# Node-type one-hot columns of the gathered row table stored as packed bf16, with a shorter row and a bf16 matmul doing the per-edge transposition

A Trainium2 kernel in raw Bass, reviewed for correctness before it was run.

## The reference

~~~python
import numpy as np
import jax
import jax.numpy as jnp
def _softmax(x, axis=-1):
    return jax.nn.softmax(x, axis=axis)
def _gelu(x):
    return jax.nn.gelu(x, approximate=True)
def _silu(x):
    return jax.nn.silu(x)
def _sigmoid(x):
    return jax.nn.sigmoid(x)
def _layernorm(x, axis=-1, eps=1e-05):
    m = jnp.mean(x, axis=axis, keepdims=True)
    v = jnp.var(x, axis=axis, keepdims=True)
    return (x - m) / jnp.sqrt(v + eps)
def _scatter_add(tgt, idx, src, axis=0):
    return tgt.at[idx].add(src)
def _segment_sum(src, seg, n):
    return jax.ops.segment_sum(src, seg, n)
kernel_name = 'mk_gnn_preln_d2_gnn_r32_1fde11'
def setup_inputs(seed: int=0):
    np.random.seed(seed)
    _w = jnp.asarray
    def _rec_inputs():
        import jax
        import jax.numpy as jnp
        _gk = jax.random.key(seed)
        x = -8.776e-05 + 1 * jax.random.normal(jax.random.fold_in(_gk, 1), (50000, 128), jnp.float32)
        src = jax.random.randint(jax.random.fold_in(_gk, 2), (25000,), 0, 50000, jnp.int32)
        dst = jax.random.randint(jax.random.fold_in(_gk, 3), (25000,), 0, 50000, jnp.int32)
        _o = jnp.argsort(dst, stable=True)
        src = src[_o]
        dst = dst[_o]
        edge_type_4 = jax.random.randint(jax.random.fold_in(_gk, 13), (25000,), 0, 4, jnp.int32)
        node_type_3 = jax.random.randint(jax.random.fold_in(_gk, 14), (50000,), 0, 3, jnp.int32)
        return (x, src, dst, edge_type_4, node_type_3)
    x, src, dst, edge_type_4, node_type_3 = _rec_inputs()
    def _L0_gnn_setup():
        import jax, jax.numpy as jnp
        import numpy as np
        import math
        N, E, D, T, R, H = (1250, 20000, 128, 3, 4, 8)
        DK = D // H
        def _hgt_forward(node_inp, node_type, edge_index, edge_type, Wk, bk, Wq, bq, Wv, bv, Wa, ba, rel_pri, rel_att, rel_msg, skip, ln_g, ln_b):
            n = node_inp.shape[0]
            out_dim = Wk.shape[2]
            n_heads, d_k = (rel_att.shape[1], rel_att.shape[2])
            sqrt_dk = math.sqrt(d_k)
            rng = jnp.arange(n)
            def type_proj(W, b):
                all_t = jnp.einsum('ni,tio->tno', node_inp, W) + b[:, None, :]
                return all_t[node_type, rng]
            k = type_proj(Wk, bk)
            q = type_proj(Wq, bq)
            v = type_proj(Wv, bv)
            src, dst = (edge_index[0], edge_index[1])
            q_e = q[dst].reshape(-1, n_heads, d_k)
            k_e = k[src].reshape(-1, n_heads, d_k)
            v_e = v[src].reshape(-1, n_heads, d_k)
            k_rot = jnp.zeros_like(k_e)
            msg = jnp.zeros_like(v_e)
            n_rel = rel_att.shape[0]
            for r in range(n_rel):
                m = (edge_type == r)[:, None, None]
                k_rot = k_rot + jnp.where(m, jnp.einsum('ehd,hdf->ehf', k_e, rel_att[r]), 0.0)
                msg = msg + jnp.where(m, jnp.einsum('ehd,hdf->ehf', v_e, rel_msg[r]), 0.0)
            att = (q_e * k_rot).sum(-1) * rel_pri[edge_type] / sqrt_dk
            seg_max = jax.ops.segment_max(att, dst, num_segments=n)
            seg_max = jnp.where(jnp.isfinite(seg_max), seg_max, 0.0)
            ex = jnp.exp(att - seg_max[dst])
            denom = jax.ops.segment_sum(ex, dst, num_segments=n)[dst] + 1e-16
            alpha = ex / denom
            out_e = (msg * alpha[:, :, None]).reshape(-1, out_dim)
            aggr = jax.ops.segment_sum(out_e, dst, num_segments=n)
            h = jax.nn.gelu(aggr, approximate=False)
            trans_all = jnp.einsum('no,top->tnp', h, Wa) + ba[:, None, :]
            trans = trans_all[node_type, rng]
            a = jax.nn.sigmoid(skip)[node_type][:, None]
            res = trans * a + node_inp * (1.0 - a)
            mu = res.mean(-1, keepdims=True)
            var = ((res - mu) ** 2).mean(-1, keepdims=True)
            normed = (res - mu) * jax.lax.rsqrt(var + 1e-05)
            return normed * ln_g[node_type] + ln_b[node_type]
        key = jax.random.key(seed)
        ks = jax.random.split(key, 16)
        glorot = lambda k, shape, fan: jax.random.normal(k, shape, jnp.float32) * math.sqrt(2.0 / fan)
        inp = {'node_inp': jax.random.normal(ks[0], (N, D), jnp.float32), 'node_type': jax.random.randint(ks[1], (N,), 0, T), 'edge_index': jax.random.randint(ks[2], (2, E), 0, N), 'edge_type': jax.random.randint(ks[3], (E,), 0, R), 'Wk': glorot(ks[4], (T, D, D), 2 * D), 'bk': jnp.zeros((T, D), jnp.float32), 'Wq': glorot(ks[5], (T, D, D), 2 * D), 'bq': jnp.zeros((T, D), jnp.float32), 'Wv': glorot(ks[6], (T, D, D), 2 * D), 'bv': jnp.zeros((T, D), jnp.float32), 'Wa': glorot(ks[7], (T, D, D), 2 * D), 'ba': jnp.zeros((T, D), jnp.float32), 'rel_pri': jnp.ones((R, H), jnp.float32), 'rel_att': glorot(ks[8], (R, H, DK, DK), 2 * DK), 'rel_msg': glorot(ks[9], (R, H, DK, DK), 2 * DK), 'skip': jnp.ones((T,), jnp.float32), 'ln_g': jnp.ones((T, D), jnp.float32), 'ln_b': jnp.zeros((T, D), jnp.float32)}
        return inp
    _L0_gnn_all = _L0_gnn_setup()
    _L0_gnn_in = {k: v for k, v in _L0_gnn_all.items() if k in ('Wk', 'bk', 'Wq', 'bq', 'Wv', 'bv', 'Wa', 'ba', 'rel_pri', 'rel_att', 'rel_msg', 'skip', 'ln_g', 'ln_b')}
    del _L0_gnn_all
    def _L1_gnn_setup():
        import jax, jax.numpy as jnp
        import numpy as np
        N_NODES = 3125
        N_EDGES = 50000
        IN_FEATS = 128
        N_HIDDEN = 128
        def _graph_conv(h, src, dst, W, b):
            n = h.shape[0]
            ones = jnp.ones(src.shape[0], dtype=h.dtype)
            out_deg = jnp.clip(jax.ops.segment_sum(ones, src, num_segments=n), 1.0)
            in_deg = jnp.clip(jax.ops.segment_sum(ones, dst, num_segments=n), 1.0)
            h = h * jax.lax.rsqrt(out_deg)[:, None]
            agg = jax.ops.segment_sum(h[src], dst, num_segments=n)
            agg = agg * jax.lax.rsqrt(in_deg)[:, None]
            return jax.nn.relu(agg @ W + b)
        key = jax.random.key(seed)
        ks = jax.random.split(key, 8)
        features = jax.random.normal(ks[0], (N_NODES, IN_FEATS), dtype=jnp.float32)
        src = jax.random.randint(ks[1], (N_EDGES,), 0, N_NODES, dtype=jnp.int64)
        dst = jax.random.randint(ks[2], (N_EDGES,), 0, N_NODES, dtype=jnp.int64)
        W1 = jax.random.normal(ks[3], (IN_FEATS, N_HIDDEN), dtype=jnp.float32) / np.sqrt(IN_FEATS)
        b1 = jnp.zeros((N_HIDDEN,), dtype=jnp.float32)
        W2 = jax.random.normal(ks[4], (N_HIDDEN, N_HIDDEN), dtype=jnp.float32) / np.sqrt(N_HIDDEN)
        b2 = jnp.zeros((N_HIDDEN,), dtype=jnp.float32)
        return {'features': features, 'W1': W1, 'b1': b1, 'W2': W2, 'b2': b2, 'src': src, 'dst': dst}
    _L1_gnn_all = _L1_gnn_setup()
    _L1_gnn_in = {k: v for k, v in _L1_gnn_all.items() if k in ('W1', 'b1', 'W2', 'b2')}
    del _L1_gnn_all
    return {'x': x, 'src': src, 'dst': dst, 'edge_type_4': edge_type_4, 'node_type_3': node_type_3, 'L0_gnn_Wk': _L0_gnn_in['Wk'], 'L0_gnn_bk': _L0_gnn_in['bk'], 'L0_gnn_Wq': _L0_gnn_in['Wq'], 'L0_gnn_bq': _L0_gnn_in['bq'], 'L0_gnn_Wv': _L0_gnn_in['Wv'], 'L0_gnn_bv': _L0_gnn_in['bv'], 'L0_gnn_Wa': _L0_gnn_in['Wa'], 'L0_gnn_ba': _L0_gnn_in['ba'], 'L0_gnn_rel_pri': _L0_gnn_in['rel_pri'], 'L0_gnn_rel_att': _L0_gnn_in['rel_att'], 'L0_gnn_rel_msg': _L0_gnn_in['rel_msg'], 'L0_gnn_skip': _L0_gnn_in['skip'], 'L0_gnn_ln_g': _L0_gnn_in['ln_g'], 'L0_gnn_ln_b': _L0_gnn_in['ln_b'], 'L1_gnn_W1': _L1_gnn_in['W1'], 'L1_gnn_b1': _L1_gnn_in['b1'], 'L1_gnn_W2': _L1_gnn_in['W2'], 'L1_gnn_b2': _L1_gnn_in['b2']}
def reference(x, src, dst, edge_type_4, node_type_3, L0_gnn_Wk, L0_gnn_bk, L0_gnn_Wq, L0_gnn_bq, L0_gnn_Wv, L0_gnn_bv, L0_gnn_Wa, L0_gnn_ba, L0_gnn_rel_pri, L0_gnn_rel_att, L0_gnn_rel_msg, L0_gnn_skip, L0_gnn_ln_g, L0_gnn_ln_b, L1_gnn_W1, L1_gnn_b1, L1_gnn_W2, L1_gnn_b2):
    import jax
    import jax.numpy as jnp
    def _L0_gnn_ref(node_inp, node_type, edge_index, edge_type, Wk, bk, Wq, bq, Wv, bv, Wa, ba, rel_pri, rel_att, rel_msg, skip, ln_g, ln_b):
        import jax, jax.numpy as jnp
        import numpy as np
        import math
        N, E, D, T, R, H = (1250, 20000, 128, 3, 4, 8)
        DK = D // H
        def _hgt_forward(node_inp, node_type, edge_index, edge_type, Wk, bk, Wq, bq, Wv, bv, Wa, ba, rel_pri, rel_att, rel_msg, skip, ln_g, ln_b):
            n = node_inp.shape[0]
            out_dim = Wk.shape[2]
            n_heads, d_k = (rel_att.shape[1], rel_att.shape[2])
            sqrt_dk = math.sqrt(d_k)
            rng = jnp.arange(n)
            def type_proj(W, b):
                all_t = jnp.einsum('ni,tio->tno', node_inp, W) + b[:, None, :]
                return all_t[node_type, rng]
            k = type_proj(Wk, bk)
            q = type_proj(Wq, bq)
            v = type_proj(Wv, bv)
            src, dst = (edge_index[0], edge_index[1])
            q_e = q[dst].reshape(-1, n_heads, d_k)
            k_e = k[src].reshape(-1, n_heads, d_k)
            v_e = v[src].reshape(-1, n_heads, d_k)
            k_rot = jnp.zeros_like(k_e)
            msg = jnp.zeros_like(v_e)
            n_rel = rel_att.shape[0]
            for r in range(n_rel):
                m = (edge_type == r)[:, None, None]
                k_rot = k_rot + jnp.where(m, jnp.einsum('ehd,hdf->ehf', k_e, rel_att[r]), 0.0)
                msg = msg + jnp.where(m, jnp.einsum('ehd,hdf->ehf', v_e, rel_msg[r]), 0.0)
            att = (q_e * k_rot).sum(-1) * rel_pri[edge_type] / sqrt_dk
            seg_max = jax.ops.segment_max(att, dst, num_segments=n)
            seg_max = jnp.where(jnp.isfinite(seg_max), seg_max, 0.0)
            ex = jnp.exp(att - seg_max[dst])
            denom = jax.ops.segment_sum(ex, dst, num_segments=n)[dst] + 1e-16
            alpha = ex / denom
            out_e = (msg * alpha[:, :, None]).reshape(-1, out_dim)
            aggr = jax.ops.segment_sum(out_e, dst, num_segments=n)
            h = jax.nn.gelu(aggr, approximate=False)
            trans_all = jnp.einsum('no,top->tnp', h, Wa) + ba[:, None, :]
            trans = trans_all[node_type, rng]
            a = jax.nn.sigmoid(skip)[node_type][:, None]
            res = trans * a + node_inp * (1.0 - a)
            mu = res.mean(-1, keepdims=True)
            var = ((res - mu) ** 2).mean(-1, keepdims=True)
            normed = (res - mu) * jax.lax.rsqrt(var + 1e-05)
            return normed * ln_g[node_type] + ln_b[node_type]
        return _hgt_forward(node_inp, node_type, edge_index, edge_type, Wk, bk, Wq, bq, Wv, bv, Wa, ba, rel_pri, rel_att, rel_msg, skip, ln_g, ln_b)
    def _L1_gnn_ref(features, W1, b1, W2, b2, src, dst):
        import jax, jax.numpy as jnp
        import numpy as np
        N_NODES = 3125
        N_EDGES = 50000
        IN_FEATS = 128
        N_HIDDEN = 128
        def _graph_conv(h, src, dst, W, b):
            n = h.shape[0]
            ones = jnp.ones(src.shape[0], dtype=h.dtype)
            out_deg = jnp.clip(jax.ops.segment_sum(ones, src, num_segments=n), 1.0)
            in_deg = jnp.clip(jax.ops.segment_sum(ones, dst, num_segments=n), 1.0)
            h = h * jax.lax.rsqrt(out_deg)[:, None]
            agg = jax.ops.segment_sum(h[src], dst, num_segments=n)
            agg = agg * jax.lax.rsqrt(in_deg)[:, None]
            return jax.nn.relu(agg @ W + b)
        h = _graph_conv(features, src, dst, W1, b1)
        h = _graph_conv(h, src, dst, W2, b2)
        return h
    edge_index = jnp.stack([src, dst])
    h = jnp.maximum(_layernorm(x, axis=-1), 0.0)
    x = x + _L0_gnn_ref(h, node_type_3, edge_index, edge_type_4, L0_gnn_Wk, L0_gnn_bk, L0_gnn_Wq, L0_gnn_bq, L0_gnn_Wv, L0_gnn_bv, L0_gnn_Wa, L0_gnn_ba, L0_gnn_rel_pri, L0_gnn_rel_att, L0_gnn_rel_msg, L0_gnn_skip, L0_gnn_ln_g, L0_gnn_ln_b)
    h = jnp.maximum(_layernorm(x, axis=-1), 0.0)
    x = x + _L1_gnn_ref(h, L1_gnn_W1, L1_gnn_b1, L1_gnn_W2, L1_gnn_b2, src, dst)
    return x
_drawn_inputs = setup_inputs
def setup_inputs(seed=0):
    import zlib
    import numpy as np
    out = dict(_drawn_inputs(seed))
    spreads = {'L0_gnn_bk': (0.0, 0.8),
     'L0_gnn_bq': (0.0, 0.8),
     'L0_gnn_bv': (0.0, 0.1),
     'L0_gnn_ba': (0.0, 0.1),
     'L0_gnn_rel_pri': (1.0, 0.6),
     'L0_gnn_skip': (1.0, 0.2),
     'L0_gnn_ln_g': (1.0, 0.2),
     'L0_gnn_ln_b': (0.0, 0.1),
     'L1_gnn_b1': (0.0, 0.471),
     'L1_gnn_b2': (0.0, 0.1)}
    factors = {}
    for name, (base, spread) in spreads.items():
        noise = np.random.default_rng([zlib.crc32(name.encode()), seed]).standard_normal(out[name].shape)
        drawn = base * np.exp(spread * noise) if base else spread * noise
        out[name] = jnp.asarray(drawn.astype(out[name].dtype))
    for name, factor in factors.items():
        out[name] = (out[name] * factor).astype(out[name].dtype)
    return out
~~~

## The kernel before

This version passed the check below.

Parts that the change does not touch are left out, as marked.

~~~python
from contextlib import ExitStack
import concourse.bass as bass
from concourse import mybir
F32 = mybir.dt.float32
BF16 = mybir.dt.bfloat16
FP16 = mybir.dt.float16
I32 = mybir.dt.int32
ALU = mybir.AluOpType
ACT = mybir.ActivationFunctionType
AX = mybir.AxisListType
P = 128
D = 128
N = 50000
E = 25000
TYPES = 3
RELS = 4
HEADS = 8
DK = D // HEADS
ET = -(-E // P)
EP = ET * P
HALF = ET // 2
U = 4
EG = ET // U
NT = -(-N // P)
NP = NT * P
LO = NT
NG = 17
NGROUPS = NT // NG
GN = NG * P
LASTN = N - (NGROUPS - 1) * GN
LASTFULL = LASTN // NG
LASTREST = LASTN - LASTFULL * NG
TG = 7
TGROUPS = ET // TG
RW = 144
NW = 131
C_RA, C_NA, C_SO, C_SI, C_IDX, C_RSTD, C_NMR, C_TYPE = 128, 129, 130, 131, 132, 133, 134, 135
NJ = 4
NGR = -(-NT // NJ)
SKIP = 100000
RESET = -1.0e38
NB = 14
NC = ET // NB
BH = NB * HEADS
BC = NC * P
HW = 2 * (NB - 1) * HEADS + HEADS
EPS = 1e-5
SPLIT = 3
K9 = TYPES * SPLIT
CW = 129
GW = 256
assert ET == NB * NC and NC % 7 == 0 and NGR * 2 == ET and (N - (NGR - 1) * NJ * P) % (NT - (NGR - 1) * NJ) == 0
assert ET == 2 * HALF and ET == U * EG and NT == NG * NGROUPS and ET == TG * TGROUPS
def bcast(ap, shape):
    return ap.to_broadcast(shape)
def hgt_then_graphconv(nc, x, src, dst, edge_type, node_type, Wk, bk, Wq, bq, Wv, bv, Wa, ba, rel_pri, rel_att,
                       rel_msg, skip, ln_g, ln_b, W1, b1, W2, b2, out):
    top = ExitStack()
    with top, nc.allow_non_contiguous_dma(reason="small parameter and index lists"):
        def dram(name, shape, dt):
            return nc.dram_tensor(name, shape, dt, kind="Internal").ap()
        xt = dram("xt", [NP, RW], F32)
        xd_rows = dram("xd_rows", [EP, NW], F32)
        ta = dram("ta", [EP + NP, D], F32)
        t1 = dram("t1", [EP + 1, D], F32)
        x1_rows = dram("x1_rows", [EP, D], F32)
        attr = dram("attr", [3, NP], F32)
        type_row = dram("type_row", [ET, 2 * TYPES, P], BF16)
        node_hot = dram("node_hot", [K9, NP], BF16)
        rel_row = dram("rel_row", [ET, RELS, P], BF16)
        keep_row = dram("keep_row", [EP], BF16)
        dst_pad = dram("dst_pad", [EP + P], I32)
        src_pad = dram("src_pad", [EP + P], I32)
        et_pad = dram("et_pad", [EP + P], I32)
        type_pad = dram("type_pad", [NP], I32)
        def sb_in(ctx):
            return lambda name, shape, dt: ctx.enter_context(nc.sbuf_tensor(name, shape, dt))
        def ps_in(ctx):
            return lambda name, shape, dt: ctx.enter_context(nc.psum_tensor(name, shape, dt))
        def sem_in(ctx):
            return lambda name: ctx.enter_context(nc.semaphore(name))
        def phase_sems(prefix=""):
            held = []
            def take(name):
                held.append(nc.alloc_semaphore(prefix + name))
                return held[-1]
            def clear():
                nc.all_engine_barrier()
                nc.clear_and_free_semaphores(held)
                nc.all_engine_barrier()
            return take, clear
        sb, sem = sb_in(top), sem_in(top)
        ident = sb("ident", [P, P], F32)
        identb = sb("identb", [P, P], BF16)
        ends_i = sb("ends_i", [P, ET, 2], I32)
        out_i = sb("out_i", [P, ET], I32)
        kk9 = sb("kk9", [P, K9], F32)
        typ9 = sb("typ9", [K9, 1], F32)
        a3 = sb("a3", [P, TYPES], F32)
        w_kv = sb("w_kv", [P, TYPES, 2, D], F32)
# ... lines 101 to 108 left out
        rb2_all = sb("rb2_all", [P, D], F32)
        ones3 = sb("ones3", [SPLIT, P], BF16)
        bias3 = sb("bias3", [SPLIT, TYPES * 3 * D], BF16)
        tab9 = sb("tab9", [K9, CW + GW], BF16)
        ats = sb("ats", [P, ET, 2, 3], F32)
        iota3 = sb("iota3", [P, 4], F32)
        count = sb("count", [1, 1], I32)
        def edge_groups(eng, body):
            body(0, True, False)
            with eng.Fori(1, EG - 1) as i:
                body(i, False, False)
            body(EG - 1, False, True)
        def aggregate(st, tmp, mean, var, link):
            nc.vector.tensor_tensor(tmp[:, 0], st[:, :, 1], st[:, :, 4], ALU.add)
# ... lines 123 to 126 left out
            link(nc.vector.scalar_tensor_tensor(tmp[:, 1], tmp[:, 1], 0.25, tmp[:, 1], ALU.mult, ALU.mult))
            return nc.vector.tensor_tensor(var, tmp[:, 1], tmp[:, 2], ALU.add)
        turn = {}
        def settle(eng, name):
# ... lines 131 to 133 left out
        def sort_edges():
            with ExitStack() as ctx:
# ... lines 136 to 150 left out
                K = 7
# ... lines 152 to 212 left out
        with ExitStack() as ctx:
# ... lines 214 to 227 left out
            with nc.Block() as block:
# ... lines 229 to 262 left out
                def _(pe):
                    pe.wait_ge(falls_step, 4)
                    nc.tensor.matmul(total[:], falls_p[:], ones[:], start=True, stop=True).then_inc(summed, 1)
            clear()
        falling = nc.values_load(count[0:1, 0:1], min_val=0, max_val=EP)
        with nc.If(falling > 0):
            sort_edges()
        with ExitStack() as ctx:
# ... lines 271 to 329 left out
            with nc.Block() as block:
                @block.sync
                def _(sp):
                    for k, (pad, at) in enumerate(((dst_pad, 1), (dst_pad, 0), (dst_pad, 2), (src_pad, 1), (et_pad, 1))):
                        sp.dma_start(rows[:, k], pad[at:at + EP].rearrange("(c q r) -> q c r", c=2, q=HALF)).then_inc(rows_in, 16)
                    sp.dma_start(ty_i[:], type_pad.rearrange("(p l) -> p l", p=P)).then_inc(ty_in, 16)
                    sp.wait_ge(flags_ready, 1)
# ... lines 337 to 340 left out
                    for k in range(SPLIT):
                        sp.dma_start(node_hot.rearrange("(t k) (p l) -> k p t l", k=SPLIT, p=P)[k], ty_hot[:]).then_inc(stored, 16)
                    sp.wait_ge(deg_ready, 1)
                    for k in range(3):
# ... lines 345 to 347 left out
                def _(act):
# ... lines 349 to 358 left out
                    for t in range(TYPES):
                        r9 = slice(SPLIT * t, SPLIT * t + SPLIT)
                        act.dma_start(sk9[r9], skip[t:t + 1].partition_broadcast(SPLIT)).then_inc(sk_in, 16)
                        act.dma_start(tab_f[r9, 0:D], ba[t].partition_broadcast(SPLIT)).then_inc(weights_in, 16)
                        act.dma_start(tab_f[r9, CW:CW + D], ln_g[t].partition_broadcast(SPLIT)).then_inc(weights_in, 16)
                        act.dma_start(tab_f[r9, CW + D:CW + GW], ln_b[t].partition_broadcast(SPLIT)).then_inc(weights_in, 16)
                        at = 2 * D * t
                        act.dma_start(bias_f[:, at:at + D], bk[t].partition_broadcast(SPLIT)).then_inc(weights_in, 16)
                        act.dma_start(bias_f[:, at + D:at + 2 * D], bv[t].partition_broadcast(SPLIT)).then_inc(weights_in, 16)
                        at = 2 * D * TYPES + D * t
                        act.dma_start(bias_f[:, at:at + D], bq[t].partition_broadcast(SPLIT)).then_inc(weights_in, 16)
                    act.wait_ge(rel_zero, 2)
                    for h in range(HEADS):
# ... lines 372 to 381 left out
                def _(pool):
                    pool.memset(rel_k[:], 0.0).then_inc(rel_zero, 1)
                    pool.memset(rel_v[:], 0.0).then_inc(rel_zero, 1)
                    pool.memset(ident[:], 0.0).then_inc(pool_c, 1)
                    pool.memset(identb[:], 0.0).then_inc(pool_c, 1)
                    pool.memset(upper[:], 1.0).then_inc(pool_c, 1)
                    pool.wait_ge(pool_c, 3)
# ... lines 389 to 393 left out
                    pool.iota(iota_i[:], [[1, LO]], base=0, channel_multiplier=0).then_inc(pool_c, 1)
                    pool.iota(kk_i[:], [[1, TYPES], [0, SPLIT]], base=0, channel_multiplier=0).then_inc(pool_c, 1)
                    pool.iota(row_i[:], [[1, 1]], base=0, channel_multiplier=1).then_inc(pool_c, 1)
                    pool.iota(node_i[:], [[1, LO]], base=EP, channel_multiplier=LO).then_inc(pool_c, 1)
# ... lines 398 to 498 left out
                def _(pe):
                    pe.wait_ge(pool_c, 6)
                    pe.wait_ge(flags_ready, 1)
                    for c in range(2):
                        for k, at in enumerate((0, 1, 3, 4)):
                            nc.tensor.transpose(tp[c][:, k], rowf[:, at, c], ident[0:HALF, 0:HALF]).then_inc(tps, 1)
                    def product(g, first, last):
                        for u in range(U):
# ... lines 507 to 513 left out
                    pe.wait_ge(tot_ready, 1)
                    nc.tensor.matmul(offs[:], upper[:], cum[:, LO - 1:LO], start=True, stop=True).then_inc(offs_ready, 1)
            with nc.Block() as block:
                @block.sync
# ... lines 518 to 521 left out
        def node_groups(eng, body):
            body(0, 0, True, False)
            body(1, 1, True, False)
            with eng.Fori(1, (NGROUPS - 1) // 2) as i:
                body(2 * i, 0, False, False)
                body(2 * i + 1, 1, False, False)
            body(NGROUPS - 1, 0, False, True)
        with ExitStack() as ctx:
            lb = sb_in(ctx)
            ls, clear = phase_sems()
            xr = [lb(f"xr{b}", [P, NG, RW], F32) for b in range(2)]
            ar = [lb(f"ar{b}", [P, 3, NG], F32) for b in range(2)]
            ty = [lb(f"ty{b}", [P, NG], I32) for b in range(2)]
# ... lines 535 to 538 left out
            tmp = lb("tmp", [P, 3, NG], F32)
            am = lb("am", [P, NG, TYPES], F32)
            om = lb("om", [P, NG], F32)
            half_set = ls("half_set")
# ... lines 543 to 549 left out
            with nc.Block() as block:
                @block.sync
                def _(sp):
                    def load(g, b, first, last):
                        if not first:
                            sp.wait_ge(written[b], wr(g, b))
                        if not last:
                            sp.dma_start(xr[b][:, :, 0:D], x[bass.ds(g * GN, GN)].rearrange("(p j) d -> p j d", p=P)).then_inc(loaded[b], 16)
                            sp.dma_start(ty[b][:], node_type[bass.ds(g * GN, GN)].rearrange("(p j) -> p j", p=P)).then_inc(loaded[b], 16)
                        else:
                            sp.wait_ge(pad_set, 1)
                            n0 = g * GN
                            n1 = n0 + LASTFULL * NG
                            sp.dma_start(xr[b][0:LASTFULL, :, 0:D], x[n0:n1].rearrange("(p j) d -> p j d", j=NG)).then_inc(loaded[b], 16)
                            sp.dma_start(xr[b][LASTFULL:LASTFULL + 1, 0:LASTREST, 0:D], x[n1:N].rearrange("(p j) d -> p j d", p=1)).then_inc(loaded[b], 16)
                            sp.dma_start(ty[b][0:LASTFULL], node_type[n0:n1].rearrange("(p j) -> p j", j=NG)).then_inc(loaded[b], 16)
                            sp.dma_start(ty[b][LASTFULL:LASTFULL + 1, 0:LASTREST], node_type[n1:N].rearrange("(p j) -> p j", p=1)).then_inc(loaded[b], 16)
                        sp.dma_start(ar[b][:], attr[:, bass.ds(g * GN, GN)].rearrange("k (p j) -> p k j", p=P)).then_inc(loaded[b], 16)
                    def wr(g, b):
                        return (g - b) * 8
                    node_groups(sp, load)
                @block.scalar
                def _(act):
                    def write(g, b, first, last):
                        act.wait_ge(row_ready, g + 1)
                        act.dma_start(xt[bass.ds(g * GN, GN)].rearrange("(p j) w -> p j w", p=P), xr[b][:]).then_inc(written[b], 16)
                    node_groups(act, write)
                    act.wait_ge(written[0], 16 * (NGROUPS // 2 + 1))
                    act.wait_ge(written[1], 16 * (NGROUPS // 2))
                @block.gpsimd
                def _(pool):
                    pool.memset(mh[:], -0.5).then_inc(half_set, 1)
                    pool.wait_ge(half_set, 1)
                    def rstd(g, b, first, last):
                        pool.wait_ge(var_ready, g + 1)
                        settle(pool, "pool")
                        pool.tensor_tensor(xr[b][:, :, C_RSTD], ve[b][:], mh[:], ALU.pow).then_inc(rstd_ready, 1)
                    node_groups(pool, rstd)
                @block.vector
                def _(dve):
                    def norm(g, b, first, last):
                        if last:
                            dve.wait_ge(written[b], 16 * (g // 2))
                            dve.memset(xr[b][:], 0.0).then_inc(stats, 1)
                            dve.memset(ty[b][:], 0).then_inc(stats, 1)
                            dve.wait_ge(stats, 11 * g + 2)
                            dve.sem_inc(pad_set, 1)
                        s0 = g * 11 + (2 if last else 0)
                        dve.wait_ge(loaded[b], (g - b) * 24 + (16 * 5 if last else 48))
                        for j in range(NG):
                            i = dve.bn_stats(st[b][:, j], xr[b][:, j, 0:D])
                        i.then_inc(stats, 1)
                        dve.wait_ge(stats, s0 + 1)
                        k = [s0 + 1]
                        def link(ins):
                            k[0] += 1
                            ins.then_inc(stats, 1)
                            dve.wait_ge(stats, k[0])
                        aggregate(st[b], tmp, mv[b][:], ve[b][:], link).then_inc(var_ready, 1)
                        dve.tensor_tensor(xr[b][:, :, C_TYPE:C_TYPE + K9],
                                          ty[b][:].rearrange("p (j o) -> p j o", o=1).to_broadcast([P, NG, K9]),
                                          kk9[:].rearrange("p (o t) -> p o t", o=1).to_broadcast([P, NG, K9]),
                                          ALU.is_equal).then_inc(stats, 1)
                        dve.tensor_copy(xr[b][:, :, C_SO:C_IDX + 1].rearrange("p j k -> p k j"), ar[b][:]).then_inc(stats, 1)
                        dve.wait_ge(stats, s0 + 5)
                        dve.tensor_tensor(am[:], xr[b][:, :, C_TYPE:C_TYPE + K9].rearrange("p j (t k) -> p j t k", k=SPLIT)[:, :, :, 0],
                                          a3[:].rearrange("p (o t) -> p o t", o=1).to_broadcast([P, NG, TYPES]), ALU.mult).then_inc(stats, 1)
                        dve.wait_ge(stats, s0 + 6)
                        dve.reduce_sum(om[:], am[:], AX.X).then_inc(stats, 1)
                        dve.wait_ge(stats, s0 + 7)
                        dve.tensor_scalar(om[:], om[:], -1.0, 1.0, ALU.mult, ALU.add).then_inc(stats, 1)
                        dve.wait_ge(rstd_ready, g + 1)
                        dve.scalar_tensor_tensor(xr[b][:, :, C_NMR], mv[b][:], -1.0, xr[b][:, :, C_RSTD], ALU.mult,
                                                 ALU.mult).then_inc(stats, 1)
                        dve.wait_ge(stats, s0 + 9)
                        dve.tensor_tensor(xr[b][:, :, C_RA], xr[b][:, :, C_RSTD], om[:], ALU.mult).then_inc(stats, 1)
                        dve.tensor_tensor(xr[b][:, :, C_NA], xr[b][:, :, C_NMR], om[:], ALU.mult).then_inc(stats, 1)
                        dve.wait_ge(stats, s0 + 11)
                        dve.sem_inc(row_ready, 1)
                    node_groups(dve, norm)
            clear()
        att_ctx = ExitStack()
        ab = sb_in(att_ctx)
        msg_all = ab("msg_all", [P, EP], F32)
        what = ab("what", [BH, BC], F32)
        att_all = what
        def place_of(s):
            return (s % NB) * NC + s // NB
        with ExitStack() as ctx:
            lb = lambda n, shape, dt: ctx.enter_context(nc.sbuf_tensor(f"att_{n}", shape, dt))
            lp = lambda n, shape, dt: ctx.enter_context(nc.psum_tensor(f"att_{n}", shape, dt))
            ls, clear = phase_sems("att_")
            RX, RM, RN, RO, RB = 6, 4, 6, 5, 6
            xsd = lb("xsd", [P, RX, 2, RW], F32)
            hh = lb("hh", [P, 2, 2, D], F32)
            hm = lb("hm", [P, 2, 2, TYPES, P], F32)
            typesT = lb("typesT", [K9, 4, 2, P], BF16)
            mask_in_t = lb("mask_in_t", [P, RM, 2, TYPES, P], BF16)
            rel_in = lb("rel_in", [P, RM, RELS, P], BF16)
            kvm = lb("kvm", [P, 2, 2, RELS, P], F32)
            qT = lb("qT", [P, 3, P], F32)
            prod = lb("prod", [P, 2, P], F32)
            bias9 = lb("bias9", [K9, 3, D], BF16)
            headw = lb("headw", [P, HW], F32)
            nxr = [lb(f"nxr{b}", [P, NJ, NW], F32) for b in range(RN)]
            noh = [lb(f"noh{b}", [K9, NJ * P], BF16) for b in range(RO)]
            nhb = lb("nhb", [P, 2, 2, D], F32)
            nx1 = [lb(f"nx1{b}", [P, NJ, D], F32) for b in range(RB)]
            nhs = [lb(f"nhs{b}", [P, NJ, D], F32) for b in range(2)]
            not_ = [lb(f"not{b}", [P, NJ, D], F32) for b in range(2)]
            nst = lb("nst", [P, 2, 2, 6], F32)
# ... lines 661 to 666 left out
            hT = lp("hT", [P, 4, P], F32)
            tT = lp("tT", [K9, 4, P], F32)
            kvc = lp("kvc", [P, 4, P], F32)
            qp = lp("qp", [P, 4, P], F32)
# ... lines 671 to 693 left out
            STEPS = ET + 15
            def on(k):
                return 0 <= k < ET
            def og(g):
                return 0 <= g < NGR
            def tiles_of(u):
                return range(2) if 2 * u + 1 < NT else range(1)
            def jn(g):
                return min(NJ, NT - g * NJ)
            with nc.Block() as block:
                @block.gpsimd
                def _(pool):
# ... lines 706 to 713 left out
                    for s in range(STEPS):
                        if on(s):
# ... lines 716 to 721 left out
                            for k in range(2):
                                pool.indirect_dma_start(
                                    out=xsd[:, v, k, :], out_offset=None, in_=xt,
                                    in_offset=bass.IndirectOffsetOnAxis(ap=ends_i[:, n, k:k + 1], axis=0)).then_inc(got[v], 16)
                        k = s - 2
                        if on(k):
                            v = k % RX
                            pool.wait_ge(got[v], k // RX * 32 + 32)
                            pool.tensor_copy(ats[:, place_of(k)], xsd[:, v, :, C_SO:C_IDX + 1]).then_inc(ats_ready, 1)
                        u = s - 6
                        if on(u):
# ... lines 733 to 758 left out
                def _(sp):
                    for t in range(TYPES):
                        at = 2 * D * TYPES + D * t
                        sp.dma_start(bias9[SPLIT * t:SPLIT * t + SPLIT, 0:2], bias3[:, 2 * D * t:2 * D * (t + 1)].rearrange("k (a d) -> k a d", a=2)).then_inc(bias_in, 16)
                        sp.dma_start(bias9[SPLIT * t:SPLIT * t + SPLIT, 2], bias3[:, at:at + D]).then_inc(bias_in, 16)
                    def node_load(g):
                        n0, j = g * NJ * P, jn(g)
# ... lines 766 to 771 left out
                    for s in range(STEPS):
# ... lines 773 to 782 left out
                        if on(k):
                            n = place_of(k)
                            sp.wait_ge(types_out, k + 1)
                            sp.dma_start(type_row[n].rearrange("(e t) p -> t e p", e=2), typesT[0:K9:SPLIT, k % 4]).then_inc(trow_out[k % 4], 16)
                        k = s - 4
                        if on(k):
# ... lines 789 to 793 left out
                        if on(k):
                            v, n = k % RX, place_of(k)
                            sp.wait_ge(got[v], k // RX * 32 + 32)
                            sp.dma_start(xd_rows[n * P:(n + 1) * P], xsd[:, v, 1, 0:NW]).then_inc(spilled[v], 16)
                        if s % 2 == 0 and og(s // 2 + 1):
                            node_load(s // 2 + 1)
                        g = (s - 9) // 2
                        if s % 2 == 1 and og(g):
                            n0, j = g * NJ * P, jn(g)
                            sp.wait_ge(not_done, 2 * g + 2)
                            rows = (min(N, n0 + j * P) - n0) // j
                            sp.dma_start(out[n0:n0 + rows * j].rearrange("(p j) d -> p j d", j=j), not_[g % 2][0:rows, 0:j]).then_inc(not_out[g % 2], 16)
                        g = (s - 12) // 2
                        if s % 2 == 0 and og(g):
# ... lines 808 to 816 left out
                def _(act):
                    for s in range(STEPS):
# ... lines 819 to 824 left out
                        if on(k):
                            act.wait_ge(types_seen, k + 1)
                            if k >= 4:
                                act.wait_ge(trow_out[k % 4], k // 4 * 16)
                                act.wait_ge(proj_ready, k - 3)
                            nc.scalar.activation(typesT[:, k % 4], tT[:, 0:2], ACT.Copy).then_inc(types_out, 1)
                        k = s - 10
                        if on(k) and k % NB == NB - 1:
# ... lines 833 to 847 left out
                        if on(k):
# ... lines 849 to 852 left out
                            for e in range(2):
                                nc.scalar.activation(hh[:, w, e], xsd[:, v, e, 0:D], ACT.Relu, bias=xsd[:, v, e, C_NMR:C_NMR + 1],
                                                     scale=xsd[:, v, e, C_RSTD:C_RSTD + 1]).then_inc(h_ready, 1)
                        k = s - 6
                        if on(k):
# ... lines 858 to 882 left out
                def _(pe):
                    pe.wait_ge(made, 4)
                    pe.wait_ge(bias_in, 16 * 2 * TYPES)
                    for s in range(STEPS):
                        k = s - 6
                        if on(k):
# ... lines 889 to 892 left out
                                pe.wait_ge(kvm_ready, k)
                            pe.wait_ge(res_done, min(s, ET))
                            for t in range(TYPES):
                                nc.tensor.matmul(qp[:, 0], w_q[:, t], hm[:, w, 1, t], start=t == 0, stop=False)
                            for e in range(2):
                                for t in range(TYPES):
                                    nc.tensor.matmul(kvc[:, e], w_kv[:, t, e], hm[:, w, 0, t], start=e == 0 and t == 0, stop=False)
                            nc.tensor.matmul(qp[:, 0], bias9[:, 2], typesT[:, k % 4, 1], start=False, stop=True)
                            for e in range(2):
                                m = nc.tensor.matmul(kvc[:, e], bias9[:, e], typesT[:, k % 4, 0], start=False, stop=e == 1)
                            m.then_inc(proj_ready, 1)
                        u = s
                        if on(u):
                            g, j = u // 2, jn(u // 2)
                            pe.wait_ge(noh_in[g % RO], g // RO * 16 + 16)
                            if u >= 1:
                                pe.wait_ge(res_done, u)
                            for i in tiles_of(u):
                                lhs = noh[g % RO][:, bass.DynSlice(u % 2 * 2 + i, P, step=j)]
                                m = nc.tensor.matmul(kvc[:, 2 + i], lhs, tab9[:, 0:D], start=True, stop=True)
                            m.then_inc(c_ready, 1)
                        u = s - 5
                        if on(u):
                            g, j = u // 2, jn(u // 2)
                            if u >= 1:
                                pe.wait_ge(x1_step, 2 * u)
                            for i in tiles_of(u):
                                lhs = noh[g % RO][:, bass.DynSlice(u % 2 * 2 + i, P, step=j)]
                                m = nc.tensor.matmul(gb[:, i], lhs, tab9[:, CW:CW + GW], start=True, stop=True)
                            m.then_inc(gb_ready, 1)
                        k = s - 4
                        if on(k):
                            pe.wait_ge(h_ready, k * 2 + 2)
                            if k >= 1:
                                pe.wait_ge(hm_ready, k)
                            for e in range(2):
                                m = nc.tensor.transpose(hT[:, e], hh[:, k % 2, e], ident[:])
                            m.then_inc(h_seen, 1)
                        k = s - 2
                        if on(k):
                            v = k % RX
                            pe.wait_ge(got[v], k // RX * 32 + 32)
                            if k >= 1:
                                pe.wait_ge(types_out, k)
                            for e in range(2):
                                m = nc.tensor.transpose(tT[:, e], xsd[:, v, e, C_TYPE:C_TYPE + K9], ident[:])
                            m.then_inc(types_seen, 1)
                        k = s - 7
                        if on(k):
                            w = k % 2
                            pe.wait_ge(kvm_ready, k + 1)
                            if k >= 1:
                                pe.wait_ge(prod_ready, k)
                                pe.wait_ge(msg_done, k)
                            for r in range(RELS):
                                nc.tensor.matmul(keyp[:, 0], rel_k[:, r], kvm[:, w, 0, r], start=r == 0, stop=r == RELS - 1)
                            for r in range(RELS):
                                m = nc.tensor.matmul(msgp[:, 0], rel_v[:, r], kvm[:, w, 1, r], start=r == 0, stop=r == RELS - 1)
                            m.then_inc(km_ready, 1)
                        k = s - 9
                        if on(k):
                            b, c = k % NB, k // NB
                            pe.wait_ge(prod_ready, k + 1)
                            if b == 0 and c >= 1:
                                pe.wait_ge(att_done, c)
                            at = (NB - 1 - b) * HEADS
                            nc.tensor.matmul(attc[:, 0], headw[:, at:at + BH], prod[:, k % 2], start=b == 0, stop=b == NB - 1).then_inc(att_ready, 1)
                @block.vector
                def _(dve):
                    sets = [0]
                    def moments(k, u, of):
                        for i in tiles_of(u):
                            m = dve.bn_stats(nst[:, k, i], of[:, u % 2 * 2 + i])
                        m.then_inc(nst_done, 1)
                        sets[0] += 1
                        return sets[0]
                    def combine(k, u, at, done):
                        g = u // 2
                        c = g + 3 * k
                        dve.wait_ge(nst_done, at)
                        if c >= 2:
                            dve.wait_ge(ve_done, c - 1)
                            if k == 0:
                                dve.wait_ge(r1_done, c - 1)
                            if og(c - 5):
                                dve.wait_ge(r2_done, c - 4)
                        for i in tiles_of(u):
                            m = dve.bn_aggr(nmv[c % 2][:, k, u % 2 * 2 + i], nst[:, k, i])
                        m.then_inc(done, 1)
                    def centre(c):
                        b = c % 2
# ... lines 984 to 1065 left out
        with ExitStack() as ctx:
            lb = lambda n, shape, dt: ctx.enter_context(nc.sbuf_tensor(f"soft_{n}", shape, dt))
            lp = lambda n, shape, dt: ctx.enter_context(nc.psum_tensor(f"soft_{n}", shape, dt))
# ... lines 1069 to 1083 left out
            with nc.Block() as block:
# ... lines 1085 to 1099 left out
                def _(pe):
                    pe.wait_ge(ends_ready, 1)
                    nc.tensor.matmul(rowp[0][:, 0], top_m[:, BC:BC + 1], ident[0:BH, 0:BH], start=True, stop=True)
                    nc.tensor.matmul(rowp[0][:, 1], preset[:, BC - 1:BC], ident[0:BH, 0:BH], start=True, stop=True).then_inc(rows_ready, 1)
                    pe.wait_ge(line_ready, 1)
                    nc.tensor.matmul(colp[0][:], carry_b[:], one[:], start=True, stop=True).then_inc(col_ready, 1)
                    pe.wait_ge(ends_ready, 2)
                    nc.tensor.matmul(rowp[1][:, 0], total[:, BC:BC + 1], ident[0:BH, 0:BH], start=True, stop=True)
                    nc.tensor.matmul(rowp[1][:, 1], dhat[:, BC - 1:BC], ident[0:BH, 0:BH], start=True, stop=True).then_inc(rows_ready, 1)
                    pe.wait_ge(line_ready, 2)
                    nc.tensor.matmul(colp[1][:], carry_b[:], one[:], start=True, stop=True).then_inc(col_ready, 1)
                @block.scalar
                def _(act):
# ... lines 1113 to 1160 left out
        with ExitStack() as ctx:
            lb = lambda n, shape, dt: ctx.enter_context(nc.sbuf_tensor(f"edge_{n}", shape, dt))
            lp = lambda n, shape, dt: ctx.enter_context(nc.psum_tensor(f"edge_{n}", shape, dt))
            ls, clear = phase_sems("edge_")
            G, groups = TG, TGROUPS
            GC = G * P
            CK = ((0, 4), (4, G))
# ... lines 1168 to 1202 left out
            with nc.Block() as block:
                @block.sync
                def _(sp):
                    def load(g):
                        if g >= 5:
                            sp.wait_ge(nm2, g - 4)
                        sp.dma_start(xr[g % 5][:], xd_rows[g * GC:(g + 1) * GC].rearrange("(t p) w -> p t w", p=P)).then_inc(xr_in[g % 5], 16)
                        if g >= 4:
                            sp.wait_ge(pg_ready, (g - 3) * 2)
# ... lines 1212 to 1272 left out
                def _(act):
# ... lines 1274 to 1279 left out
                    for s in steps:
                        if on(s):
# ... lines 1282 to 1284 left out
                            for j in range(G):
                                nc.scalar.activation(hb[s % 2][:, j], xr[s % 5][:, j, 0:D], ACT.Relu, bias=xr[s % 5][:, j, C_NA:C_NA + 1],
                                                     scale=xr[s % 5][:, j, C_RA:C_RA + 1]).then_inc(hb_done, 1)
                            gelu(s, 0)
                        g = s - 4
# ... lines 1290 to 1312 left out
                def _(pe):
                    def spread(g, ck):
# ... lines 1315 to 1318 left out
                        if g * 2 + ck >= 1:
                            pe.wait_ge(wm_done, g * 2 + ck)
                        nc.tensor.matmul(wB[:, 0:w], expand[:, blk], what[:, at:at + w], start=True, stop=True).then_inc(w_ready, 1)
                        if g * 2 + ck >= 1:
                            pe.wait_ge(scan_done, g * 2 + ck)
                        nc.tensor.matmul(dB[:, 0:w], expand[:, blk], dhat[:, at:at + w], start=True, stop=True).then_inc(d_ready, 1)
                    def project(g, ck):
                        j0, j1 = CK[ck]
# ... lines 1327 to 1363 left out
                def _(dve):
# ... lines 1365 to 1409 left out
                    for s in steps:
# ... lines 1411 to 1417 left out
                        if on(g):
                            b = g % 2
                            dve.wait_ge(rstd2, g + 1)
                            if g >= 2:
                                dve.wait_ge(hs_done, g - 1)
                            dve.tensor_tensor(sc3[b][:], rstd[1][b][:], xr[g % 5][:, :, C_SO], ALU.mult).then_inc(small, 1)
                            n[0] += 1
                            dve.wait_ge(small, n[0])
# ... lines 1426 to 1445 left out
        R = 14
        CHUNKS = ET // R
        keep = sb("keep", [P, EP], BF16)
        idx = sb("idx", [P, 2, ET], I32)
        def conv_phase(second):
            name = "conv2" if second else "conv1"
            ctx = ExitStack()
            with ctx:
                def lb(n, shape, dt):
                    return ctx.enter_context(nc.sbuf_tensor(f"{name}_{n}", shape, dt))
                def lp(n, shape, dt):
                    return ctx.enter_context(nc.psum_tensor(f"{name}_{n}", shape, dt))
                ls, clear = phase_sems(name + "_")
                LAG = 8
# ... lines 1460 to 1473 left out
                with nc.Block() as block:
# ... lines 1475 to 1522 left out
                    def _(pe):
                        for n in range(ET + 1):
                            if n < ET:
# ... lines 1526 to 1529 left out
                                if n >= 2:
                                    pe.wait_ge(s_ready, n - 1)
                                nc.tensor.transpose(pT[:, n % 2, 0:P], row[:, n % R], ident[:]).then_inc(t_ready, 1)
                            k = n - 1
                            if k >= 0:
                                pe.wait_ge(s_ready, k + 1)
                                if k >= 2:
                                    pe.wait_ge(v_ready, k - 1)
                                nc.tensor.matmul(pm[:, k % 2, 0:D], sT[:, k % R], w[:], start=True, stop=True).then_inc(m_ready, 1)
                    @block.vector
                    def _(dve):
# ... lines 1541 to 1572 left out
_INS = ['x', 'src', 'dst', 'edge_type_4', 'node_type_3', 'L0_gnn_Wk', 'L0_gnn_bk', 'L0_gnn_Wq', 'L0_gnn_bq', 'L0_gnn_Wv',
        'L0_gnn_bv', 'L0_gnn_Wa', 'L0_gnn_ba', 'L0_gnn_rel_pri', 'L0_gnn_rel_att', 'L0_gnn_rel_msg', 'L0_gnn_skip',
        'L0_gnn_ln_g', 'L0_gnn_ln_b', 'L1_gnn_W1', 'L1_gnn_b1', 'L1_gnn_W2', 'L1_gnn_b2']
_OUTS = [((N, D), 'float32')]
def kernel(**inputs):
# ... lines 1578 to 1583 left out
    for name in _INS:
        a = _np.ascontiguousarray(inputs[name])
        arrays[f"in_{name}_dram"] = a
        args.append(nc.dram_tensor(f"in_{name}_dram", a.shape, _mybir.dt.from_np(a.dtype), kind="ExternalInput").ap())
    for i, (shape, dtype) in enumerate(_OUTS):
        dt = _mybir.dt.from_np(_np.dtype(dtype))
        args.append(nc.dram_tensor(f"out_{i}_dram", shape, dt, kind="ExternalOutput").ap())
# ... lines 1591 to 1595 left out
~~~

## The change

Each row of `xt` carries nine one-hot type columns beside the features and the normalisation scalars. The change stores those nine flags as bf16 inside five fp32 columns, so a row shrinks from 144 to 140 words and every per-edge gather moves fewer bytes. A helper, `type_cols`, gives the bf16 view to both the node phase that writes the flags and the attention phase that reads them. The attention phase then transposes them with a one-pass bf16 matmul against `identb` instead of an fp32 transpose.

~~~diff
--- before.py
+++ after.py
@@ -31,9 +31,9 @@
 LASTFULL = LASTN // NG
 LASTREST = LASTN - LASTFULL * NG
 TG = 7
 TGROUPS = ET // TG
-RW = 144
+RW = 140
 NW = 131
 C_RA, C_NA, C_SO, C_SI, C_IDX, C_RSTD, C_NMR, C_TYPE = 128, 129, 130, 131, 132, 133, 134, 135
 NJ = 4
 NGR = -(-NT // NJ)
@@ -50,8 +50,10 @@
 CW = 129
 GW = 256
 assert ET == NB * NC and NC % 7 == 0 and NGR * 2 == ET and (N - (NGR - 1) * NJ * P) % (NT - (NGR - 1) * NJ) == 0
 assert ET == 2 * HALF and ET == U * EG and NT == NG * NGROUPS and ET == TG * TGROUPS
+def type_cols(rows):
+    return rows[:, :, C_TYPE:RW].bitcast(BF16)[:, :, 0:K9]
 def bcast(ap, shape):
     return ap.to_broadcast(shape)
 def hgt_then_graphconv(nc, x, src, dst, edge_type, node_type, Wk, bk, Wq, bq, Wv, bv, Wa, ba, rel_pri, rel_att,
                        rel_msg, skip, ln_g, ln_b, W1, b1, W2, b2, out):
@@ -605,15 +607,16 @@
                             k[0] += 1
                             ins.then_inc(stats, 1)
                             dve.wait_ge(stats, k[0])
                         aggregate(st[b], tmp, mv[b][:], ve[b][:], link).then_inc(var_ready, 1)
-                        dve.tensor_tensor(xr[b][:, :, C_TYPE:C_TYPE + K9],
+                        types = type_cols(xr[b][:])
+                        dve.tensor_tensor(types,
                                           ty[b][:].rearrange("p (j o) -> p j o", o=1).to_broadcast([P, NG, K9]),
                                           kk9[:].rearrange("p (o t) -> p o t", o=1).to_broadcast([P, NG, K9]),
                                           ALU.is_equal).then_inc(stats, 1)
                         dve.tensor_copy(xr[b][:, :, C_SO:C_IDX + 1].rearrange("p j k -> p k j"), ar[b][:]).then_inc(stats, 1)
                         dve.wait_ge(stats, s0 + 5)
-                        dve.tensor_tensor(am[:], xr[b][:, :, C_TYPE:C_TYPE + K9].rearrange("p j (t k) -> p j t k", k=SPLIT)[:, :, :, 0],
+                        dve.tensor_tensor(am[:], types.rearrange("p j (t k) -> p j t k", k=SPLIT)[:, :, :, 0],
                                           a3[:].rearrange("p (o t) -> p o t", o=1).to_broadcast([P, NG, TYPES]), ALU.mult).then_inc(stats, 1)
                         dve.wait_ge(stats, s0 + 6)
                         dve.reduce_sum(om[:], am[:], AX.X).then_inc(stats, 1)
                         dve.wait_ge(stats, s0 + 7)
@@ -934,9 +937,9 @@
                             pe.wait_ge(got[v], k // RX * 32 + 32)
                             if k >= 1:
                                 pe.wait_ge(types_out, k)
                             for e in range(2):
-                                m = nc.tensor.transpose(tT[:, e], xsd[:, v, e, C_TYPE:C_TYPE + K9], ident[:])
+                                m = nc.tensor.matmul(tT[:, e], type_cols(xsd[:, v, e:e + 1])[:, 0], identb[:], start=True, stop=True)
                             m.then_inc(types_seen, 1)
                         k = s - 7
                         if on(k):
                             w = k % 2
~~~

## The check

The check is the build for the chip, then a run in the instruction-level simulator with its race detector on. The run must end, and the outputs must be finite and agree with the reference within bounds. The ways it can end:

A. it passes
B. a data race: two accesses to the same memory (SBUF, PSUM or DRAM) that nothing orders, a PSUM bank conflict among them
C. a semaphore race: a wait that different increments can meet, or an increment or clear that is not ordered with a wait and can change what the wait sees
D. deadlock or hang: instructions wait on each other for ever, whether the build finds the cycle, the simulator stops, or the run times out
E. NaN or inf turns up in an output or on the way
F. wrong values: finite, but they differ from the reference by more than the check allows
G. a read of memory that was never written or still holds another tile's data, or an access out of bounds
H. the build refuses the kernel: no space, an operand or instruction that the hardware rules do not allow, or a check of the builder such as low-precision accumulation
I. the chip stops the program with an error

## The review, before the run

**Layout.** `C_TYPE` is 135 and `RW` is 140, so `rows[:, :, C_TYPE:RW]` is five fp32 words, or ten bf16 slots, and `[:, :, 0:K9]` keeps nine. The view starts at byte 540 of the row, which is aligned for bf16. The innermost run is contiguous and the outer step doubles from 140 to 280 elements. `(t k)` with `k=SPLIT` still splits 9 into 3×3. Flags are 0.0 or 1.0, exact in bf16.

**Other readers of the row.** The gather writes `xsd[:, v, k, :]` from `xt`, and both have width `RW`. `ats` takes `C_SO:C_IDX + 1`, columns 130 to 132. `xd_rows` takes `0:NW`, columns 0 to 130. The activation uses `C_NMR` and `C_RSTD`, columns 134 and 133. None reaches column 135, so no shown fp32 compute instruction reads a packed word.

**The tenth slot: least trusted.** Before, 135 + 9 = 144, so every word of `xr` was written. Now the upper half of word 139 is written by no instruction for groups 0 to 21. The only full write is `dve.memset(xr[b][:], 0.0)` under `if last`, which covers group 22 in `xr[0]`.

The store `act.dma_start(xt[...], xr[b][:])` carries that half-word to DRAM, and the gather brings it into `xsd`. Unwritten memory is filled with NaN. The high half of a NaN word makes word 139 a NaN as fp32, whatever flag sits below. Earlier phases may have left other bytes there, but probably not on all 128 partitions.

Who computes on it? The `am` product reads slots 0, 3 and 6. The matmul reads slots 0 to 8. Slot 9 is never an arithmetic operand, so NaN cannot reach an output. The remaining risk is a simulator check on values that a DMA moves as fp32. That would stop the first `xt` store, as E or G. A memset of the pad in both buffers would remove the doubt.

**Matmul.** Stationary `[128, 9]` bf16 and moving `identb` `[128, 128]` bf16 give `[9, 128]` in fp32 PSUM, the shape of `tT[:, e]`. This is `types.T @ I`, the same value as the transpose. `identb` is a top-level tensor zeroed in setup. `pool_c` counts three memsets, and PE then waits for 6, which fits one build step for each of `ident`, `identb` and `upper`. `clear()` and its barriers separate the phases.

**PSUM.** `tT` is 4×128 fp32, exactly one bank. The `start=True` for e=1 clears written-bits over the bank, not the data of e=0 (the Trainium skill, "PSUM — Partial Sum Buffer"). Each product is a single matmul, so nothing accumulates afterwards. `gb[:, i]` already uses this form.

**Ordering.** `pe.wait_ge(got[v], k // RX * 32 + 32)` covers both gathers of the slot. `pe.wait_ge(types_out, k)` holds the overwrite of `tT` until ScalarE has copied the previous pair. `m.then_inc(types_seen, 1)` still sits on the second PE instruction, which completes after the first. No wait or increment changed.

**Vector counts.** A normal group still makes eleven `stats` increments, with two more in the last. The `is_equal` write and the `ar` copy are both waited for at `s0 + 5` before `types` is read.

**Builder rules.** Int32 and fp32 inputs with a bf16 output, and bf16 times fp32 into fp32, are ordinary VectorE conversions. No reduction lands in bf16, because `am` and `om` are unchanged. The `bitcast` of a strided slice to a narrower dtype is the one builder call with some doubt. SBUF use falls.

**Numerics.** The flags and identity are exact, so results should match the earlier version.

Chances: A 50%, B 1%, C 1%, D 1%, E 26%, F 3%, G 10%, H 7%, I 1%.

Forecast: A

## The result

The version read memory that it had not written, or went out of bounds.

~~~text
RuntimeError: Attempt to read data for sbuf tensor xr0 (id: 80) accessed memory that's potentially conflicting with
  - pair_i (line 79, 
~~~

## The repair

A later version passed the same check. Against the failing version:

~~~diff
--- before.py
+++ after.py
@@ -574,27 +574,30 @@
                 def _(act):
                     def write(g, b, first, last):
                         act.wait_ge(row_ready, g + 1)
                         act.dma_start(xt[bass.ds(g * GN, GN)].rearrange("(p j) w -> p j w", p=P), xr[b][:]).then_inc(written[b], 16)
                     node_groups(act, write)
                     act.wait_ge(written[0], 16 * (NGROUPS // 2 + 1))
                     act.wait_ge(written[1], 16 * (NGROUPS // 2))
                 @block.gpsimd
                 def _(pool):
+                    for b in range(2):
+                        pool.memset(xr[b][:, :, RW - 1:RW], 0.0).then_inc(half_set, 1)
                     pool.memset(mh[:], -0.5).then_inc(half_set, 1)
-                    pool.wait_ge(half_set, 1)
+                    pool.wait_ge(half_set, 3)
                     def rstd(g, b, first, last):
                         pool.wait_ge(var_ready, g + 1)
                         settle(pool, "pool")
                         pool.tensor_tensor(xr[b][:, :, C_RSTD], ve[b][:], mh[:], ALU.pow).then_inc(rstd_ready, 1)
                     node_groups(pool, rstd)
                 @block.vector
                 def _(dve):
+                    dve.wait_ge(half_set, 2)
                     def norm(g, b, first, last):
                         if last:
                             dve.wait_ge(written[b], 16 * (g // 2))
                             dve.memset(xr[b][:], 0.0).then_inc(stats, 1)
                             dve.memset(ty[b][:], 0).then_inc(stats, 1)
                             dve.wait_ge(stats, 11 * g + 2)
                             dve.sem_inc(pad_set, 1)
                         s0 = g * 11 + (2 if last else 0)
                         dve.wait_ge(loaded[b], (g - b) * 24 + (16 * 5 if last else 48))
~~~

## Which parts matter

Each of these was run through the same check:

- only the part of the repair at lines 583 to 584 (from `pool.memset(mh[:], -0.5).then_inc(half_set, 1)`) of the failing version: failed with a data race ("RaceCondition: Single-core race (core 0) / WRITE(xr0) without proper synchronization with prior op WRITE(xr0) which is Pool instruction #21, but this WRITE is only synchronized with Pool instructions through #20. / Prior Instruction I-1015 :  PL Memset out=[dt.float32@xr0_set+139:[[2380, 128], [140, 17]]] mode=Const constant=0  update:S[half_set]++1")
- only the part of the repair at lines 592 to 592 (from `def norm(g, b, first, last):`) of the failing version: deadlocked ("DeadlockException: Deadlock detected! / simulate(): machine quiescent with 5 timeline(s) still parked — deadlock: /   core 0 I-1018: parked on SemWait { wait: SyncWait { sync_type: semaphore, id: 106, ant_name: Some("var_ready"), wait_mode: sem_ge_imm, wait_value: Some(1), wait_reg: None }, receive_overhead_ns: 8 }")

## Why

**The fault.** Three lines together cause it. `RW = 140` makes a row of `xr` 140 fp32 words, or 560 bytes. `rows[:, :, C_TYPE:RW].bitcast(BF16)[:, :, 0:K9]` gives nine of the ten bf16 slots in words 135 to 139. The store `act.dma_start(xt[...], xr[b][:])` reads all 560 bytes.

The writers of one row in an ordinary group are these:
- the `x` load, words 0 to 127;
- `C_RA` and `C_NA`, words 128 and 129;
- the `ar` copy, words 130 to 132;
- `C_RSTD` and `C_NMR`, words 133 and 134;
- `is_equal` through `types`, 18 bytes from byte 540 to byte 557.

Bytes 558 and 559 have no writer. They recur 17 times per partition, once for each `j`. Before the change the nine flags were fp32 words 135 to 143 of a 144-word row, so the row was full. The only write of whole rows, `dve.memset(xr[b][:], 0.0)`, stands under `if last` and comes too late for the earlier stores.

**How the message arises.** Group 0 uses `xr[0]`, and its store is the first access that covers those bytes. The other reads of `xr[0]` take `0:D`, the scalars, and slots 0, 3 and 6 of `types`, all written beforehand. The message names `pair_i` as a holder of the bytes, which makes it a tensor of earlier code that has given up its space. The check therefore refused the read as "potentially conflicting with - pair_i".

The message is cut off and does not name the instruction. That it is the store follows from the list of writers and readers above. The declaration of `pair_i` is not printed.

**The repair.** The loop `pool.memset(xr[b][:, :, RW - 1:RW], 0.0)` writes word 139 of every row in both buffers. No later printed instruction writes the upper half until the last group zeroes it again in `xr[0]`, so one memset before the loops is enough. This cures the read: the bytes become defined.

Word 139 also holds slot 8, which VectorE writes with `is_equal`. With only the memset part, the run ended in a race between a later write of `xr0` and the Pool memset at `xr0_set+139`. In group 0 the only printed write that overlaps that word is `is_equal`. Had the memset landed second, it would have zeroed the third copy of the last type's flag. `dve.wait_ge(half_set, 2)` orders the two: it is met once both row memsets are counted.

That line alone deadlocked. Pool's order is the `mh` memset, which raises `half_set` to 1, then its wait for 1, which passes, then `pool.wait_ge(var_ready, g + 1)`. VectorE's first step is the wait for `half_set` to reach 2, ahead of the `aggregate` that raises `var_ready`. Nothing else shown raises `half_set`. VectorE waits for an increment that no instruction makes, and Pool waits for VectorE.

So the memset is the cure, and the VectorE wait makes the memset safe. `pool.wait_ge(half_set, 3)` keeps Pool's own wait for `mh` exact, because `mh` is now the third increment.

**What plays no part.** The bf16 matmul into `tT`, the gathers and the PSUM use are the same in the version that passed.

**Not settled.** No run shows `xr[1]` failing by itself. The same arithmetic applies to it in group 1. The memset-only run raced at a write that, in group 0, comes before the store, so only the full repair shows the store passing.

## On a chip

By the code shown, only the checker objects to the missing write. The stale half-word would travel through `xt` into `xsd`, but the matmul reads slots 0 to 8 and the `am` product reads slots 0, 3 and 6, so no printed arithmetic uses it. This rests on the printed code alone, and some readers may stand in the lines left out.

## The review in hindsight

The review found the exact bytes. It counted 135 + 9 = 144 for the old row, saw that the upper half of word 139 "is written by no instruction for groups 0 to 21", and named the store as the reader. It still forecast A.

The step that went wrong is "The remaining risk is a simulator check on values that a DMA moves as fp32." It judged the bytes by their value. The check that fired asks whether the bytes read belong to the tensor being read, and a DMA store is a read like any other.

The clue was in its own sentence "Earlier phases may have left other bytes there". Earlier phases open and close `ExitStack` blocks of SBUF tensors before `xr` is allocated. Reused space was therefore the case to weigh, and it points to G. The review gave E 26% and G 10%.

"A memset of the pad in both buffers would remove the doubt" named the cure but not the ordering it may need. The run with Pool memsets of word 139 but no VectorE wait raced, because that word also holds slot 8.

## What to carry to other kernels

When fields are packed into a narrower dtype, count the bytes written against the bytes that each later whole-row copy or store reads. An odd number of 2-byte values in 4-byte words leaves a half-word that those values do not fill. The check can refuse a DMA's read of such bytes even when no arithmetic uses them, so a field nobody computes on still needs a writer. If the padding is cleared by another engine in a word shared with live data, order that clear before the data write.
